# A change to a kernel

A Trainium2 kernel in raw Bass. Each change is traced through the code before it is run; then its result is given, and at the end why.

## The kernel

This version passes the check below. Parts that the changes do not touch are left out, as marked.

~~~python
from contextlib import ExitStack
import concourse.bass as bass
from concourse import mybir
ALU = mybir.AluOpType
ACT = mybir.ActivationFunctionType
AX = mybir.AxisListType
F32 = mybir.dt.float32
F32R = mybir.dt.float32r
F16 = mybir.dt.float16
D = 512
NB = 2
S = 2048
KEYS = 128
# ... lines 14 to 20 stand in the diff
NX = 7
NM = 4
NT = 2
NZ = 3
NO = 8
SQ = 8.0
# ... lines 27 to 45 stand in the diff
            0: [("WO", c - 2, 0)],
            1: [("WO", c - 2, 1)],
            2: [("FF", c - 3, 0)],
# ... lines 49 to 55 stand in the diff
        lates = list(range(base + len(mid), len(fills)))
        items = []
        if 0 <= v - 2 < NS:
            items += [("PT", v - 2, 0), ("PT", v - 2, 1)]
        items += [("G", n) for n in mids]
        if 0 <= v + 1 < NS:
            items += [("S", v + 1, 0), ("S", v + 1, 1)]
        if 0 <= v - 3 < NS:
            items += [("PV", v - 3)]
# ... lines 65 to 83 stand in the diff
            return stack.enter_context(nc.semaphore(name))
        base = 16512
        top = nc.sbuf_usable_end
        stack.enter_context(nc.sbuf_tensor("arena", [128, (top - base) // 4 - 16], F32))
        pos = [base]
        def sb(name, shape, dt, where=None):
            n = 2 if dt == F16 else 4
            for s in shape[1:]:
                n *= s
            n = (n + 31) // 32 * 32
            a = pos[0] if where is None else where
            if where is None:
                pos[0] += n
            assert a + n <= top, (name, a + n, top)
            return nc.alloc_sbuf_tensor_at(name, shape, dt, offset=a), a
        xs, _ = sb("xs", [128, NX, 2, D], F32)
        xtr, _ = sb("xtr", [128, NT, 4, CH], F32)
        xth, _ = sb("xth", [128, 2, 4, CH], F16)
        xtl, _ = sb("xtl", [128, 2, 4, CH], F16)
        srow, _ = sb("srow", [128, 2, CH], F16)
        wz, _ = sb("wz", [128, D], F16)
        stok, _ = sb("stok", [128, 2, 2, 128], F32)
        wqh, _ = sb("wqh", [128, 4, D], F16)
        wql, _ = sb("wql", [128, 4, D], F16)
        woh, _ = sb("woh", [128, 4, D], F16)
# ... lines 109 to 115 stand in the diff
        vs, _ = sb("vs", [128, NB, D], F32)
        ident, _ = sb("ident", [128, 128], F32)
        ms, _ = sb("ms", [128, NM, 2, KEYS], F32)
        zs, _ = sb("zs", [128, NZ, 2, 4, KEYS], F32)
        pt, a_pt = sb("pt", [128, 2, 4, CH], F32)
        rec, a_rec = sb("rec", [128, 2, CH], F32)
        rzb, _ = sb("rzb", [128, 2, 8, 32], F32)
        cn, a_cn = sb("cn", [128, 2, CH], F32)
        ch, a_ch = sb("ch", [128, 2, 4, CH], F16)
        cl, a_cl = sb("cl", [128, 2, 4, CH], F16)
        x1, a_x1 = sb("x1", [128, NO, D], F32)
        x1nh, _ = sb("x1nh", [128, 2, D], F16)
        x1nl, _ = sb("x1nl", [128, 2, D], F16)
        x1h, _ = sb("x1h", [128, 2, 4, 128], F16)
        x1l, _ = sb("x1l", [128, 2, 4, 128], F16)
        mh, _ = sb("mh", [128, 4, D], F16)
        ml, _ = sb("ml", [128, 4, D], F16)
        assert pos[0] == a_x1 + 32768
        tb, _ = sb("tb", [128, 4, D], F32)
        bob, _ = sb("bob", [128, D], F32)
        bfb, _ = sb("bfb", [128, D], F32)
        selh, _ = sb("selh", [128, 128], F16)
        selb, _ = sb("selb", [128, 128], F32)
        bkc, _ = sb("bkc", [128, 4], F32)
        half, _ = sb("half", [128, 2, 2], F32)
        st1, _ = sb("st1", [128, 2, 6], F32)
        ag1, _ = sb("ag1", [128, 2, 2, 2], F32)
        ve1, _ = sb("ve1", [128, 2], F32)
        rs1, _ = sb("rs1", [128, 4, 2], F32)
        h16, _ = sb("h16", [128, 2, 2], F16)
        st2, _ = sb("st2", [128, 2, 6], F32)
        ag2, _ = sb("ag2", [128, 2, 2], F32)
        ve2, _ = sb("ve2", [128, 2], F32)
        rs2, _ = sb("rs2", [128, NO], F32)
        stu, _ = sb("stu", [128, 6], F32)
        agu, _ = sb("agu", [128, 2], F32)
        nmin, _ = sb("nmin", [128, 4, 8], F32)
        nbias, _ = sb("nbias", [128, 4, 8], F32)
        zsum, _ = sb("zsum", [128, 4, 8], F32)
        rz, _ = sb("rz", [128, 4, 8], F32)
        us, a_us = sb("us", [128, 4, D], F32)
# ... lines 157 to 163 stand in the diff
        kl, _ = sb("kl", [128, 4, NB, KEYS], F16)
        lp, _ = sb("lp", [128, 16, 512], F32, a_x1)
        wqs, _ = sb("wqs", [128, 4, D], F32, a_us)
        wos, _ = sb("wos", [128, 4, D], F32, a_wv)
        bank = [stack.enter_context(nc.psum_tensor(f"bank{i}", [128, 512], F32)) for i in range(8)]
        A, PB, CX, G = bank[0:2], bank[2:4], bank[4], bank[5:8]
        d_x = [sem(f"d_x{i}") for i in range(NX)]
        d_m = [sem(f"d_m{i}") for i in range(NM)]
        d_q = [sem(f"d_q{i}") for i in range(2)]
        d_o = [sem(f"d_o{i}") for i in range(NO)]
# ... lines 174 to 180 stand in the diff
        g_done, sc_done, pt_done, pv_done = (sem(n) for n in ("g_done", "sc_done", "pt_done", "pv_done"))
        g_hi, ex_done, pt_copied, ch_done = (sem(n) for n in ("g_hi", "ex_done", "pt_copied", "ch_done"))
        w_hi, rc_done = sem("w_hi"), sem("rc_done")
        h1_done, h2_done, st_done, wz_hi = (sem(n) for n in ("h1_done", "h2_done", "st_done", "wz_hi"))
        g_free, tt_done, eq_done, mn_done = (sem(n) for n in ("g_free", "tt_done", "eq_done", "mn_done"))
        rz_done, cn_done, s1_done, a1_done, s2_done, a2_done, w_lo = (
            sem(n) for n in ("rz_done", "cn_done", "s1_done", "a1_done", "s2_done", "a2_done", "w_lo"))
        u_done, wz_lo, l0_done = sem("u_done"), sem("wz_lo"), sem("l0_done")
        p_l1, p_l2, p_zero = (sem(n) for n in ("p_l1", "p_l2", "p_zero"))
        p_const, p_ms, p_nb, p_cl, p_st, p_xb, p_r2, p_x1b, p_sm, p_l, p_rz = (
            sem(n) for n in ("p_const", "p_ms", "p_nb", "p_cl", "p_st", "p_xb", "p_r2", "p_x1b", "p_sm", "p_l", "p_rz"))
        hi_count = {}
        for n, f in enumerate(fills):
            if f[0] in ("Q", "M", "K", "W1"):
                hi_count[n] = len(hi_count) + 1
# ... lines 196 to 200 left out
        def w_view(w):
            return w.rearrange("(k p) n -> p k n", p=128)
        def stack_head(eng, c, j):
# ... lines 204 to 219 stand in the diff
            def load_x(c):
                if c >= NX:
                    sp.wait_ge(g_free, at["WO", c - NX, 1] + 1)
                sp.dma_start(xs[:, c % NX], x_d[:, c]).then_inc(d_x[c % NX], 16)
            def load_xt(c):
                if c == NT:
                    sp.wait_ge(l0_done, 1)
                elif c > NT:
                    sp.wait_ge(p_l1, c - NT)
                sp.dma_start(xtr[:, c % NT], xt[:, c]).then_inc(d_xt[c % NT], 16)
            def load_mask(c):
                if c >= NM:
                    sp.wait_ge(tt_done, 2 * (4 * (c - NM) + 3) + 2)
                sp.dma_start(ms[:, c % NM], m_d[:, c]).then_inc(d_m[c % NM], 16)
            def stack_q(c):
# ... lines 235 to 241 stand in the diff
                sp.wait_ge(p_l2, n + 1)
                if c >= 1:
                    sp.wait_ge(g_done, at["FF", c - 1, t] + 1)
                for src, dst in ((x1nh, x1h), (x1nl, x1l)):
                    sp.dma_start_transpose(dst[:, t], src[:, t]).then_inc(d_t2[t], 16)
            def store(c, t):
                n = tile_of(c, t)
                sp.wait_ge(g_free, at["FF", c, t] + 1)
# ... lines 250 to 314 stand in the diff
        def _(pe):
            def split_mm(o, pairs):
                mm = []
                for (h, l), (m, n) in pairs:
                    mm += [(h, m), (h, n), (l, m)]
                for i, (a, b) in enumerate(mm):
                    last = pe.matmul(o, a, b, start=(i == 0), stop=(i == len(mm) - 1))
                return last
            def full_mm(o, pairs):
                for i, (a, b) in enumerate(pairs):
                    last = pe.matmul(o, a, b, start=(i == 0), stop=(i == len(pairs) - 1))
                return last
# ... lines 327 to 331 left out
            def fill(n):
                kind, c, *rest = fills[n]
                f = rest[0] if rest else 0
                o = G[n % 3]
                if n >= 3:
                    pe.wait_ge(g_free, n - 2)
                if kind == "CT":
                    if c == 0:
                        pe.wait_ge(d_eye, 16)
                        pe.wait_ge(d_cx, 16)
                    for k in range(4):
# ... lines 343 to 352 stand in the diff
                    last = full_mm(o[:], [(selh[:], w[:, k, :]) for w in (wqh, wql) for k in range(4)] + [(selb[:], bqb[:])])
                elif kind == "ST":
# ... lines 355 to 361 stand in the diff
                    u, dt = divmod(c, 2)
                    pairs = []
                    for part in range(2):
                        for k in range(2):
                            lhs = lp[:, 4 * (2 * u + part), 256 * k + 128 * dt:256 * k + 128 * dt + 128]
                            pairs.append((lhs, tb[:, 2 * part + k, :]))
                    last = full_mm(o[:], pairs)
                elif kind == "M":
                    pe.wait_ge(g_free, at["U", 3] + 1)
# ... lines 371 to 388 stand in the diff
                    pe.wait_ge(w_lo, 4)
                    pe.wait_ge(ch_done, 4 * c + 4)
                    pe.wait_ge(p_cl, 4 * c + 4)
                    g = slice(128 * f, 128 * f + 128)
                    last = split_mm(o[:], [((ch[:, c % 2, k, g], cl[:, c % 2, k, g]), (woh[:, k, :], wol[:, k, :]))
                                           for k in range(4)])
                elif kind == "FF":
                    pe.wait_ge(g_free, at["M", 3] + 1)
                    pe.wait_ge(d_t2[f], 32 * (c + 1))
                    last = split_mm(o[:], [((x1h[:, f, k, :], x1l[:, f, k, :]), (mh[:, k, :], ml[:, k, :]))
                                           for k in range(4)])
                last.then_inc(g_done, 1)
# ... lines 401 to 412 stand in the diff
                last.then_inc(sc_done, 1)
            def turn(s, f):
                n = 2 * s + f
                pe.wait_ge(ex_done, s + 1)
                if n >= 2:
                    pe.wait_ge(pt_copied, n - 1)
                for i in range(2):
                    for t in range(2):
                        a = 256 * i + 128 * t
                        last = pe.transpose(PB[f][:, a:a + 128], zs[:, s % NZ, t, 2 * f + i, :], ident[:])
                last.then_inc(pt_done, 1)
            def weigh(s):
                c, g = divmod(s, 4)
                b = c // (NC // NB)
                pe.wait_ge(pt_copied, 2 * s + 2)
                if s >= 1:
                    pe.wait_ge(cn_done, s)
                else:
                    pe.wait_ge(g_free, at["V", 0] + 1)
                pe.wait_ge(p_rz, s + 1)
                for t in range(2):
                    pe.transpose(CX[:, 256 + 128 * t:384 + 128 * t],
                                 rzb[:, s % 2, 4 * t:4 * t + 4, :], ident[:])
                for j in range(4):
                    h = 32 * (4 * g + j)
# ... lines 438 to 453 stand in the diff
                if c == 0:
                    act.wait_ge(p_zero, 2)
                return act.copy(srow[0:64, c % 2], src[0:64, 256:512])
            def hi(n):
                kind, c, *rest = fills[n]
                if kind == "ST":
                    act.wait_ge(g_done, n + 1)
                    stat_copy(G[n % 3], c).then_inc(st_done, 1)
                if n not in hi_count:
                    return
                f = rest[0] if rest else 0
                src = G[n % 3]
                act.wait_ge(g_done, n + 1)
                if kind == "M":
                    last = act.activation(mh[:, c, :], src[:], ACT.Identity, scale=SO)
# ... lines 469 to 484 stand in the diff
                act.wait_ge(d_xt[c % NT], 16 * (c // NT + 1))
                if c >= 2:
                    act.wait_ge(g_done, at["Q", c - 2, 3] + 1)
                act.copy(xth[:, c % 2], xtr[:, c % NT]).then_inc(h1_done, 1)
            def norm_hi2(c, t):
                n = tile_of(c, t)
                act.wait_ge(g_free, at["WO", c, t] + 1)
# ... lines 492 to 494 left out
            def exps(s, t):
                if t == 0:
                    act.wait_ge(p_nb, s + 1)
                for j in range(4):
                    z = zs[:, s % NZ, t, j, :]
                    i = 4 * t + j
                    last = act.activation(z, z, ACT.Exp, bias=nbias[:, s % 4, i:i + 1], scale=-NEG,
                                          accum_out=zsum[:, s % 4, i:i + 1])
                if t == 1:
                    last.then_inc(ex_done, 1)
# ... lines 505 to 512 left out
            def ctx_hi(s):
                c, g = divmod(s, 4)
                act.wait_ge(cn_done, s + 1)
# ... lines 516 to 530 stand in the diff
                    copy_rec(v - 4)
                if 0 <= v - 1 < NS:
                    exps(v - 1, 0)
                if 0 <= v - 2 < NS:
                    copy_pt(v - 2, 0)
                    copy_pt(v - 2, 1)
                if 0 <= v - 1 < NS:
                    exps(v - 1, 1)
                if 0 <= v - 4 < NS:
                    ctx_hi(v - 4)
                for n in held + mids:
                    hi(n)
                if r == 1 and 0 <= c - 2 < NC:
# ... lines 544 to 558 stand in the diff
                kind, c, *rest = fills[n]
                f = rest[0] if rest else 0
                src = G[n % 3]
                if n in hi_count:
                    dve.wait_ge(g_hi, hi_count[n])
                elif kind == "ST":
                    dve.wait_ge(st_done, c + 1)
# ... lines 566 to 572 stand in the diff
                elif kind == "U":
                    dve.bn_stats(stu[:], src[:]).then_inc(u_done, 1)
# ... lines 575 to 577 left out
                    last = dve.tensor_scalar(us[:, c, :], src[:], agu[:, 0:1], 1.0 / D, ALU.subtract, ALU.mult)
                elif kind == "M":
# ... lines 580 to 589 stand in the diff
                    dve.wait_ge(wz_lo, 1)
                    dve.engine_nop().then_inc(g_free, 1)
                    return
                elif kind == "ST":
                    dve.engine_nop().then_inc(g_free, 1)
                    return
                elif kind == "Q":
                    last = dve.tensor_tensor(ql[:, c % 2, f, :], src[:, 0:256], qh[:, c % 2, f, :], ALU.subtract)
                elif kind == "WO":
# ... lines 599 to 609 left out
                last.then_inc(g_free, 1)
            def mask_mul(s, t):
                n = 2 * s + t
                c = s // 4
                dve.wait_ge(sc_done, n + 1)
                dve.wait_ge(p_ms, c + 1)
                if t == 0 and s >= NZ:
                    dve.wait_ge(pt_done, 2 * (s - NZ) + 2)
                dve.tensor_tensor(zs[:, s % NZ, t], A[n % 2][:].rearrange("p (h k) -> p h k", h=4),
                                  ms[:, c % NM, t, :].unsqueeze(1).broadcast_to([128, 4, KEYS]),
                                  ALU.mult).then_inc(tt_done, 1)
            def zero_to_neg(s):
                z = zs[:, s % NZ].rearrange("p t h k -> p (t h k)")
                dve.wait_ge(tt_done, 2 * s + 2)
                dve.scalar_tensor_tensor(out=z, in0=z, scalar=0.0, in1=z, op0=ALU.is_equal,
                                         op1=ALU.subtract).then_inc(eq_done, 1)
            def least(s):
                dve.wait_ge(eq_done, s + 1)
                dve.tensor_reduce(nmin[:, s % 4, :], zs[:, s % NZ].rearrange("p t h k -> p (t h) k"),
                                  AX.X, ALU.min).then_inc(mn_done, 1)
# ... lines 630 to 632 left out
            def ctx_norm(s):
# ... lines 634 to 636 left out
                dve.tensor_tensor(cn[:, s % 2, :], CX[:, 0:256], rec[:, s % 2, :], ALU.mult).then_inc(cn_done, 1)
            def split_lo0():
                dve.wait_ge(h1_done, 1)
                dve.tensor_tensor(xtl[:, 0], xtr[:, 0], xth[:, 0], ALU.subtract).then_inc(l0_done, 1)
            def stats1(c, t):
# ... lines 642 to 648 left out
                dve.bn_stats(st1[:, t, :], xs[:, c % NX, t, :]).then_inc(s1_done, 1)
            def mean1(c, t):
# ... lines 651 to 656 stand in the diff
                if n >= 2:
                    dve.wait_ge(p_r2, n - 1)
                dve.bn_stats(st2[:, t, :], x1[:, n % NO, :]).then_inc(s2_done, 1)
            def mean2(c, t):
# ... lines 661 to 680 stand in the diff
                if 0 <= v < NS:
                    zero_to_neg(v)
                if 0 <= v - 4 < NS:
                    ctx_norm(v - 4)
                if 0 <= v < NS:
                    least(v)
# ... lines 687 to 693 stand in the diff
                    tasks.append((stats2, mean2, c - 2, 1))
                for stats, _, *ct in tasks:
                    stats(*ct)
                if 0 <= v - 2 < NS:
                    recip(v - 2)
                for _, mean, *ct in tasks:
                    mean(*ct)
                if v in (6, 7):
                    k = slice(2 * (v - 6), 2 * (v - 6) + 2)
                    dve.wait_ge(w_hi, 3)
                    dve.scalar_tensor_tensor(out=wol[:, k], in0=wos[:, k], scalar=SO, in1=woh[:, k],
                                             op0=ALU.mult, op1=ALU.subtract).then_inc(w_lo, 1)
        @block.gpsimd
        def _(pool):
# ... lines 708 to 712 left out
            def stat_cols(c):
                pool.wait_ge(a1_done, 2 * c + 2)
                a = ag1[:, c % 2]
                step(pool.tensor_scalar(ve1[:], a[:, :, 1], EPS, None, ALU.add))
                if c >= 4:
                    pool.wait_ge(p_ms, c - 3)
                pool.tensor_tensor(rs1[:, c % 4], ve1[:], half[:, 0], ALU.pow)
                step(pool.tensor_tensor(a[:, :, 1], ve1[:], half[:, 1], ALU.pow))
                step(pool.tensor_copy(h16[:], a))
                if c >= 2:
                    pool.wait_ge(st_done, c - 1)
                z = stok[:, c % 2, :, 0:64].rearrange("p t (u w) -> p t u w", u=2)[:, :, :, 0:2]
                step(pool.tensor_copy(z, h16[:].unsqueeze(2).broadcast_to([128, 2, 2, 2])))
                pool.tensor_tensor(stok[:, c % 2, :, 2:4], a, h16[:], ALU.subtract).then_inc(p_st, 1)
            def split_lo(c):
                pool.wait_ge(h1_done, c + 1)
                pool.tensor_tensor(xtl[:, c % 2], xtr[:, c % NT], xth[:, c % 2], ALU.subtract).then_inc(p_l1, 1)
            def add_bo(c, t):
                if c == 0 and t == 0:
                    pool.wait_ge(d_bb, 2 * 16)
                pool.wait_ge(a1_done, 2 * c + t + 1)
                z = xs[:, c % NX, t, :]
                pool.tensor_tensor(z, z, bob[:], ALU.add).then_inc(p_xb, 1)
            def rstd2(c, t):
# ... lines 737 to 739 left out
                if n >= NO:
                    pool.wait_ge(g_free, at["FF", (n - NO) // 2, t] + 1)
                pool.tensor_tensor(rs2[:, n % NO:n % NO + 1], ve2[:, t:t + 1], half[:, 0, 0:1], ALU.pow).then_inc(p_r2, 1)
            def norm_lo2(c, t):
                n = tile_of(c, t)
                pool.wait_ge(h2_done, n + 1)
                pool.tensor_tensor(x1nl[:, t], x1[:, n % NO, :], x1nh[:, t], ALU.subtract).then_inc(p_l2, 1)
            def add_bf(c, t):
# ... lines 748 to 752 left out
                pool.tensor_tensor(z, z, bfb[:], ALU.add).then_inc(p_x1b, 1)
            def scale_mask(c):
                pool.wait_ge(d_m[c % NM], 16 * (c // NM + 1))
                pool.wait_ge(p_st, c + 1)
                for t in range(2):
                    z = ms[:, c % NM, t]
                    last = pool.tensor_scalar(z, z, rs1[:, c % 4, t:t + 1], MASK_SCALE, ALU.mult, ALU.mult)
                last.then_inc(p_ms, 1)
            def bias(s):
                pool.wait_ge(mn_done, s + 1)
                if s >= 4:
                    pool.wait_ge(ex_done, s - 3)
                pool.tensor_scalar(nbias[:, s % 4, :], nmin[:, s % 4, :], NEG, None, ALU.mult).then_inc(p_nb, 1)
            def spread(s):
# ... lines 767 to 769 left out
                pool.tensor_copy(rzb[:, s % 2], rz[:, s % 4, :].unsqueeze(2).broadcast_to([128, 8, 32])).then_inc(p_rz, 1)
            def ctx_lo(s):
                c, g = divmod(s, 4)
                pool.wait_ge(ch_done, s + 1)
                pool.tensor_tensor(cl[:, c % 2, g, :], cn[:, s % 2, :], ch[:, c % 2, g, :],
                                   ALU.subtract).then_inc(p_cl, 1)
            def fold(q):
                o1, o2 = ((ALU.add, ALU.add), (ALU.subtract, ALU.add),
                          (ALU.add, ALU.subtract), (ALU.subtract, ALU.subtract))[q]
                pool.wait_ge(d_lp[q], 16)
                for i, (a, b, o) in enumerate(((0, 1, o1), (2, 3, o1), (0, 2, o2))):
                    if i == 2:
                        pool.wait_ge(p_l, 3 * q + 2)
                    a, b = 4 * q + a, 4 * q + b
                    pool.tensor_tensor(lp[:, a, :], lp[:, a, :], lp[:, b, :], o).then_inc(p_l, 1)
            pool.memset(half[:, 0], -0.5).then_inc(p_const, 1)
# ... lines 786 to 801 stand in the diff
                    add_bf(c - 3, 0)
                    add_bf(c - 3, 1)
                if r == 1 and 0 <= c - 2 < NC:
                    rstd2(c - 2, 0)
                if r == 2 and 0 <= c - 2 < NC:
                    rstd2(c - 2, 1)
# ... lines 808 to 829 stand in the diff
    n = D // 2
    k = np.arange(n)
    p, q = k, (D - k) % D
# ... lines 833 to 847 left out
    parts = np.stack([m.reshape(2, 128, n).transpose(1, 0, 2).reshape(128, 2 * n) for m in l1 + l2 + l3 + l4], 1)
    return np.ascontiguousarray(parts)
def select_rows():
    import numpy as np
    sums, pick = np.zeros((128, 128), np.float16), np.zeros((128, 128), np.float32)
    sums[:, [0, 2, 32]] = -1.0
    pick[0, [1, 3, 33]] = SQ
# ... lines 855 to 864 left out
def kernel(x, ctx_1024, mask_Bx1xSxS2_fk0, L0_xattn_wq_w, L0_xattn_wq_b, L0_xattn_wk_w, L0_xattn_wk_b,
# ... lines 866 to 881 left out
    args = [nc.dram_tensor(n, a.shape, mybir.dt.from_np(a.dtype), kind="ExternalInput").ap()
            for n, a in arrays.items()]
    args.append(nc.dram_tensor("out_0", (NB, S, D), F32, kind="ExternalOutput").ap())
# ... lines 885 to 887 left out
~~~

## The check

Each version is built for the chip and then run in the instruction-level simulator with its race detector on. The run must end, and the outputs must be finite and agree with the reference within bounds. A version can fail by a data race, a semaphore race, a deadlock, NaN or inf, wrong values, a read of memory that it has not written, or a refusal by the build. The simulator fills memory that was never written with NaN and refuses most reads of bytes that still belong to an earlier tile.

## Change 1, to the kernel above

~~~diff
--- before.py
+++ after.py
@@ -14,7 +14,7 @@
 CH = 256
 NC = NB * S // CH
 NS = 4 * NC
-V0, V1 = -11, NS + 16
+V0, V1 = 2, NS + 16
 NEG = 1e9
 MASK_SCALE = 1e-9 / 32.0 ** 0.5 / 8.0
 EPS = 1e-5
@@ -27,19 +27,22 @@
 SO = 16.0
 def plan():
     fills, slots, held = [], {}, []
+    lead = [("CT", 0), ("CT", 1), ("K", 0), ("K", 1), ("ST", 0), ("W1", 0), ("Q", 0, 0), ("Q", 0, 1), ("S", 0),
+            ("Q", 0, 2), ("Q", 0, 3), ("S", 1), ("ST", 1), ("Q", 1, 0), ("Q", 1, 1), ("Q", 1, 2), ("S", 2),
+            ("Q", 1, 3)]
+    front = []
+    for f in lead:
+        if f[0] == "S":
+            front += [("S", f[1], 0), ("S", f[1], 1)]
+        else:
+            front.append(("G", len(fills)))
+            fills.append(f)
     early = {
-        -10: [("CT", 0)],
-        -9: [("K", 0)],
-        -8: [("W1", 0), ("ST", 0)],
-        -7: [("Q", 0, 0), ("Q", 0, 1)],
-        -6: [("Q", 0, 2), ("Q", 0, 3)],
-        -5: [("ST", 1), ("V", 0)],
-        -4: [("Q", 1, 0), ("Q", 1, 1)],
-        0: [("Q", 1, 2), ("Q", 1, 3), ("ST", 2)],
-        1: [("CT", 1), ("K", 1)], 2: [("V", 1)],
-        3: [("U", 0)], 4: [("U", 1)], 5: [("U", 2)], 6: [("U", 3)],
-        7: [("M", 0)], 9: [("M", 1)], 10: [("M", 2)], 11: [("M", 3)],
+        2: [("V", 0), ("ST", 2)], 3: [("V", 1)],
+        4: [("U", 0)], 5: [("U", 1)], 6: [("U", 2)], 7: [("U", 3)],
+        8: [("M", 0)], 9: [("M", 1)], 10: [("M", 2)], 11: [("M", 3)],
     }
+    queries = {2: [(2, 0), (2, 1)], 3: [(2, 2)], 4: [(2, 3), (3, 0)], 5: [(3, 1), (3, 2)]}
     for v in range(V0, V1):
         c, r = divmod(v, 4)
         mid = {
@@ -49,7 +52,7 @@
             3: [("FF", c - 3, 1)],
         }[r]
         mid = [f for f in mid if 0 <= f[1] < NC] + early.get(v, [])
-        late = [f for f in [("Q", c + 2, r)] if 2 <= f[1] < NC]
+        late = [("Q",) + f for f in queries.get(v, [divmod(v + 9, 4)]) if f[0] < NC]
         base = len(fills)
         fills += mid + late
         mids = list(range(base, base + len(mid)))
@@ -65,19 +68,19 @@
         items += [("G", n) for n in lates]
         slots[v] = (items, held, mids)
         held = lates
-    return fills, slots
+    return fills, front, slots
 def stats_slot(c, t):
-    return (-10, -7, -4)[c] if c < 3 else 4 * (c - 4) + 2 + t
+    return 4 * (c - 4) + 2 + t
 def small_slot(c):
-    return (-9, -6, -3)[c] if c < 3 else 4 * (c - 3)
+    return 2 if c == 3 else 4 * (c - 3)
 def hi_slot(c):
-    return (-10, -6, -3)[c] if c < 3 else 4 * (c - 3)
+    return 2 if c == 3 else 5 if c == 4 else 4 * (c - 3)
 def lo_slot(c):
-    return (-8, -5, -2)[c] if c < 3 else 4 * (c - 3) + 3
-def bo_slot(c, t):
-    return c + 1 if c < 3 else 4 * (c - 3) + 2 if t == 0 else 4 * (c - 2)
+    return 3 if c == 3 else 4 * (c - 3) + 2
+def bo_slot(c):
+    return c + 5 if c < 5 else 4 * (c - 3) + 3
 def build(nc, x, xt, ctx_in, mask, wq, bq, wk, bk, wv, bv, wo, bo, lparts, tables, bf, eye, sums, pick, out):
-    fills, slots = plan()
+    fills, front, slots = plan()
     at = {f: n for n, f in enumerate(fills)}
     with ExitStack() as stack:
         def sem(name):
@@ -109,7 +112,7 @@
         wol, _ = sb("wol", [128, 4, D], F16)
         qh, _ = sb("qh", [128, 2, 4, CH], F16)
         ql, _ = sb("ql", [128, 2, 4, CH], F16)
-        qs0, _ = sb("qs0", [128, 4, 4, CH], F16)
+        qs0, a_qs = sb("qs0", [128, 4, 4, CH], F16)
         qs1, _ = sb("qs1", [128, 4, 4, CH], F16)
         qs = [qs0, qs1]
         ks, _ = sb("ks", [128, 4, 4, NB, KEYS], F16)
@@ -157,7 +160,8 @@
         wvs, a_wv = sb("wvs", [128, 4, D], F32)
         wks, _ = sb("wks", [128, 4, D], F32, a_pt)
         cxs, _ = sb("cxs", [128, NB, D], F32, a_ch)
-        cxt, _ = sb("cxt", [128, NB, 4, KEYS], F32, a_cl)
+        cxt, _ = sb("cxt", [128, 4, NB, KEYS], F32, a_cl)
+        kbd, _ = sb("kbd", [128, 2, 4, 4, KEYS], F16, a_qs)
         bvb, _ = sb("bvb", [128, D], F32, a_cn)
         bqb, _ = sb("bqb", [128, D], F32, a_rec)
         kh, _ = sb("kh", [128, 4, NB, KEYS], F16)
@@ -174,7 +178,7 @@
         d_eye, d_cx, d_wk, d_wv, d_wo, d_bb = (sem(f"d_{n}") for n in ("eye", "cx", "wk", "wv", "wo", "bb"))
         d_wq = [sem(f"d_wq{i}") for i in range(2)]
         d_b, d_bv, d_tb, d_sel = (sem(f"d_{n}") for n in ("b", "bv", "tb", "sel"))
-        d_ks = [sem(f"d_ks{i}") for i in range(NB)]
+        d_ks, kb_done, p_kz = sem("d_ks"), sem("kb_done"), sem("p_kz")
         d_xt = [sem(f"d_xt{i}") for i in range(NT)]
         d_lp = [sem(f"d_lp{i}") for i in range(4)]
         d_t2 = [sem(f"d_t2{i}") for i in range(2)]
@@ -204,16 +208,18 @@
             for k, src in enumerate((qh, ql, qh)):
                 eng.dma_start(qs[c % 2][32 * k:32 * k + 32, :, j, :],
                               src[32 * j:32 * j + 32, c % 2, :, :]).then_inc(d_q[c % 2], 16)
-        def stack_k(eng, b, parts):
-            for k in parts:
+        def stack_k(eng):
+            for k in range(3):
                 if k == 2:
-                    eng.wait_ge(g_free, at["K", b] + 1)
+                    eng.wait_ge(g_free, at["K", 1] + 1)
                 else:
-                    eng.wait_ge(g_hi, hi_count[at["K", b]])
+                    eng.wait_ge(g_hi, hi_count[at["K", 1]])
                 src = kl if k == 2 else kh
                 for j in range(4):
-                    eng.dma_start(ks[32 * k:32 * k + 32, :, j, b, :],
-                                  src[32 * j:32 * j + 32, :, b, :]).then_inc(d_ks[b], 16)
+                    eng.dma_start(ks[32 * k:32 * k + 32, :, j, :, :],
+                                  src[32 * j:32 * j + 32, :, :, :]).then_inc(d_ks, 16)
+        def row(v):
+            return v.rearrange("(o n) -> o n", o=1).broadcast_to([128, D])
         block = stack.enter_context(nc.Block())
         @block.sync
         def _(sp):
@@ -235,7 +241,7 @@
                 sp.wait_ge(g_free, at["Q", c, 3] + 1)
                 if c >= 2:
                     sp.wait_ge(sc_done, 2 * (4 * (c - 2) + 3) + 2)
-                for j in range(2 if c == 0 else 4):
+                for j in range(4):
                     stack_head(sp, c, j)
             def turn_x1n(c, t):
                 n = tile_of(c, t)
@@ -250,65 +256,58 @@
                 sp.dma_start(o_d[:, n], x1[:, n % NO, :]).then_inc(d_o[n % NO], 16)
             def load_parts(i):
                 sp.dma_start(lp[:, 4 * i:4 * i + 4, :], lparts[:, 4 * i:4 * i + 4, :]).then_inc(d_lp[i], 16)
-            def row(v):
-                return v.rearrange("(o n) -> o n", o=1).broadcast_to([128, D])
             sp.dma_start(cxs[:], ctx_in.rearrange("b k d -> k b d")).then_inc(d_cx, 16)
             sp.dma_start(ident[:], eye).then_inc(d_eye, 16)
+            load_x(0)
             sp.dma_start(wks[:], w_view(wk)).then_inc(d_wk, 16)
             for i in range(2):
                 sp.dma_start(wqs[:, 2 * i:2 * i + 2], w_view(wq)[:, 2 * i:2 * i + 2]).then_inc(d_wq[i], 16)
             load_xt(0)
-            load_x(0)
-            sp.dma_start(bkc[:], bk).then_inc(d_b, 16)
-            sp.dma_start(selh[:], sums).then_inc(d_sel, 16)
-            sp.dma_start(selb[:], pick).then_inc(d_sel, 16)
-            sp.dma_start(bqb[:], row(bq)).then_inc(d_sel, 16)
+            load_mask(0)
+            load_x(1)
             load_xt(1)
-            load_x(1)
+            load_x(2)
             sp.dma_start(wvs[:], w_view(wv)).then_inc(d_wv, 16)
             sp.dma_start(bvb[:], row(bv)).then_inc(d_bv, 16)
-            load_mask(0)
-            load_x(2)
+            load_mask(1)
+            load_parts(0)
+            stack_k(sp)
+            load_xt(2)
             load_x(3)
-            load_parts(0)
-            stack_k(sp, 0, (1, 2))
+            load_parts(1)
+            load_parts(2)
+            load_parts(3)
             sp.dma_start(tb[:], tables).then_inc(d_tb, 16)
-            load_mask(1)
+            load_xt(3)
+            sp.dma_start(bob[:], row(bo)).then_inc(d_bb, 16)
+            sp.dma_start(bfb[:], row(bf)).then_inc(d_bb, 16)
+            load_x(4)
+            load_mask(2)
+            stack_q(1)
+            load_xt(4)
             for v in range(V0, V1):
                 c, r = divmod(v, 4)
-                if v == -5:
-                    load_xt(2)
-                    stack_q(0)
-                    load_xt(3)
-                    load_parts(1)
-                    sp.dma_start(bob[:], row(bo)).then_inc(d_bb, 16)
-                    sp.dma_start(bfb[:], row(bf)).then_inc(d_bb, 16)
-                    load_x(4)
-                    load_parts(2)
-                    load_parts(3)
-                if v == 1:
-                    stack_q(1)
-                if v == 2:
-                    stack_k(sp, 1, (0, 1, 2))
                 if v == 3:
                     sp.wait_ge(g_done, at["V", 1] + 1)
                     sp.dma_start(wos[:], w_view(wo)).then_inc(d_wo, 16)
+                if v == 5:
+                    stack_q(2)
                 if r == 0 and 0 <= c - 3 < NC:
                     turn_x1n(c - 3, 1)
-                if r == 0 and 2 <= c + 2 < NC:
+                if r == 0 and 3 <= c + 2 < NC:
                     load_mask(c + 2)
                 if r == 0 and 0 <= c - 4 < NC:
                     store(c - 4, 1)
-                if r == 0 and 4 <= c + 4 < NC:
+                if r == 0 and 5 <= c + 4 < NC:
                     load_xt(c + 4)
-                if r == 1 and 2 <= c + 1 < NC:
-                    stack_q(c + 1)
                 if r == 3 and 0 <= c - 2 < NC:
                     turn_x1n(c - 2, 0)
                 if r == 3 and 5 <= c + 5 < NC:
                     load_x(c + 5)
                 if r == 3 and 0 <= c - 3 < NC:
                     store(c - 3, 0)
+                if r == 3 and 3 <= c + 2 < NC:
+                    stack_q(c + 2)
             for i in range(NO):
                 sp.wait_ge(d_o[i], 16 * len(range(i, 2 * NC, NO)))
         @block.tensor
@@ -343,10 +342,11 @@
                         last = pe.transpose(o[:, 128 * k:128 * k + 128], cxs[:, c, 128 * k:128 * k + 128], ident[:])
                 elif kind == "K":
                     pe.wait_ge(d_wk, 16)
-                    pe.wait_ge(g_free, at["CT", c] + 1)
-                    for g in range(4):
-                        last = full_mm(o[:, 128 * g:128 * g + 128],
-                                       [(wks[:, k, 128 * g:128 * g + 128], cxt[:, c, k, :]) for k in range(4)])
+                    pe.wait_ge(g_free, at["CT", 1] + 1)
+                    for i in range(2):
+                        g = 128 * (2 * c + i)
+                        last = full_mm(o[:, 256 * i:256 * i + 256],
+                                       [(wks[:, k, g:g + 128], cxt[:, k]) for k in range(4)])
                 elif kind == "W1":
                     pe.wait_ge(d_sel, 3 * 16)
                     pe.wait_ge(w_lo, 2)
@@ -355,7 +355,7 @@
                     last = stat_rows(o, c)
                 elif kind == "V":
                     pe.wait_ge(d_wv, 16)
-                    last = full_mm(o[:], [(cxt[:, c, k, :], wvs[:, k, :]) for k in range(4)])
+                    last = full_mm(o[:], [(cxt[:, k, c, :], wvs[:, k, :]) for k in range(4)])
                 elif kind == "U":
                     pe.wait_ge(p_l, 6 if c < 2 else 12)
                     pe.wait_ge(d_tb, 16)
@@ -371,18 +371,20 @@
                     last = full_mm(o[:], [(us[:, k, 128 * c:128 * c + 128], tb[:, k, :]) for k in range(4)])
                 elif kind == "Q":
                     pe.wait_ge(w_lo, 2)
-                    pe.wait_ge(wz_lo, 1)
                     if c == 0:
                         pe.wait_ge(l0_done, 1)
                     else:
                         pe.wait_ge(p_l1, c)
-                    pe.wait_ge(st_done, c + 1)
                     g = slice(128 * f, 128 * f + 128)
                     mm = []
                     for k in range(4):
                         mm += [(wqh[:, k, g], xth[:, c % 2, k]), (wql[:, k, g], xth[:, c % 2, k]),
                                (wqh[:, k, g], xtl[:, c % 2, k])]
-                    last = full_mm(o[:, 0:256], mm + [(wz[:, g], srow[:, c % 2])])
+                    for i, (a, b) in enumerate(mm):
+                        pe.matmul(o[:, 0:256], a, b, start=(i == 0), stop=False)
+                    pe.wait_ge(wz_lo, 1)
+                    pe.wait_ge(st_done, c + 1)
+                    last = pe.matmul(o[:, 0:256], wz[:, g], srow[:, c % 2], start=False, stop=True)
                     if f == 2 and 3 <= c + 1 < NC:
                         last = stat_rows(o, c + 1)
                 elif kind == "WO":
@@ -401,12 +403,22 @@
             def scores(s, t):
                 n = 2 * s + t
                 c, g = divmod(s, 4)
-                if g == 0 and c % (NC // NB) == 0:
-                    pe.wait_ge(d_ks[c // (NC // NB)], 12 * 16)
-                if g == 0:
-                    pe.wait_ge(d_q[c % 2], 12 * 16 * (c // 2 + 1))
                 if n >= 2:
                     pe.wait_ge(tt_done, n - 1)
+                if c == 0:
+                    pe.wait_ge(kb_done, 8)
+                    pe.wait_ge(g_free, at["Q", 0, g] + 1)
+                    tok = slice(128 * t, 128 * t + 128)
+                    for j in range(4):
+                        last = full_mm(A[n % 2][:, 128 * j:128 * j + 128],
+                                       [(qh[:, 0, g, tok], kbd[:, 0, g, j, :]), (ql[:, 0, g, tok], kbd[:, 0, g, j, :]),
+                                        (qh[:, 0, g, tok], kbd[:, 1, g, j, :])])
+                    last.then_inc(sc_done, 1)
+                    return
+                if s == 4:
+                    pe.wait_ge(d_ks, 12 * 16)
+                if g == 0:
+                    pe.wait_ge(d_q[c % 2], 12 * 16 * ((c + 1) // 2))
                 for j in range(4):
                     last = pe.matmul(A[n % 2][:, 128 * j:128 * j + 128], qs[c % 2][0:96, g, j, 128 * t:128 * t + 128],
                                      ks[0:96, g, j, c // (NC // NB), :], start=True, stop=True)
@@ -438,16 +450,15 @@
                     last = pe.matmul(CX[32 * j:32 * j + 32, 0:256], vs[:, b, h:h + 32],
                                      pt[:, s % 2, j, :], start=True, stop=True)
                 last.then_inc(pv_done, 1)
-            for v in range(V0, V1):
-                for item in slots[v][0]:
-                    if item[0] == "S":
-                        scores(*item[1:])
-                    elif item[0] == "G":
-                        fill(item[1])
-                    elif item[0] == "PT":
-                        turn(*item[1:])
-                    else:
-                        weigh(item[1])
+            for item in front + [i for v in range(V0, V1) for i in slots[v][0]]:
+                if item[0] == "S":
+                    scores(*item[1:])
+                elif item[0] == "G":
+                    fill(item[1])
+                elif item[0] == "PT":
+                    turn(*item[1:])
+                else:
+                    weigh(item[1])
         @block.scalar
         def _(act):
             def stat_copy(src, c):
@@ -469,16 +480,19 @@
                 elif kind == "K":
                     if c == 0:
                         act.wait_ge(d_b, 16)
-                    for g in range(4):
-                        last = act.activation(kh[:, g, c], src[:, 128 * g:128 * g + 128], ACT.Identity,
-                                              bias=bkc[:, g:g + 1])
+                    for i in range(2):
+                        g = 2 * c + i
+                        last = act.activation(kh[:, g].rearrange("p b k -> p (b k)"), src[:, 256 * i:256 * i + 256],
+                                              ACT.Identity, bias=bkc[:, g:g + 1])
                 elif kind == "W1":
                     last = act.copy(wz[:], src[:])
                 elif kind == "Q":
                     if f == 2 and 3 <= c + 1 < NC:
                         stat_copy(src, c + 1).then_inc(st_done, 1)
-                    if f == 0 and c >= 2:
-                        act.wait_ge(d_q[c % 2], 12 * 16 * (c // 2))
+                    if f == 0 and c == 2:
+                        act.wait_ge(sc_done, 8)
+                    if f == 0 and c >= 3:
+                        act.wait_ge(d_q[c % 2], 12 * 16 * ((c - 1) // 2))
                     last = act.copy(qh[:, c % 2, f, :], src[:, 0:256])
                 last.then_inc(g_hi, 1)
             def split_hi(c):
@@ -516,15 +530,34 @@
                 if g == 0 and c >= 2:
                     act.wait_ge(g_done, at["WO", c - 2, 1] + 1)
                 act.copy(ch[:, c % 2, g, :], cn[:, s % 2, :]).then_inc(ch_done, 1)
+            act.dma_start(bkc[:], bk).then_inc(d_b, 16)
+            act.dma_start(selh[:], sums).then_inc(d_sel, 16)
+            act.dma_start(selb[:], pick).then_inc(d_sel, 16)
+            act.dma_start(bqb[:], row(bq)).then_inc(d_sel, 16)
+            for i in range(2):
+                k = slice(2 * i, 2 * i + 2)
+                act.wait_ge(d_wq[i], 16)
+                act.activation(wqh[:, k], wqs[:, k], ACT.Identity, scale=SQ).then_inc(w_hi, 1)
+            hi(at["K", 0])
+            hi(at["K", 1])
+            split_hi(0)
+            hi(at["ST", 0])
+            hi(at["W1", 0])
+            split_hi(1)
+            for f in range(4):
+                hi(at["Q", 0, f])
+            exps(0, 0)
+            hi(at["ST", 1])
+            hi(at["Q", 1, 0])
+            exps(0, 1)
+            hi(at["Q", 1, 1])
+            split_hi(2)
+            hi(at["Q", 1, 2])
+            hi(at["Q", 1, 3])
             for v in range(V0, V1):
                 c, r = divmod(v, 4)
                 held, mids = slots[v][1:]
-                if v == -10:
-                    for i in range(2):
-                        k = slice(2 * i, 2 * i + 2)
-                        act.wait_ge(d_wq[i], 16)
-                        act.activation(wqh[:, k], wqs[:, k], ACT.Identity, scale=SQ).then_inc(w_hi, 1)
-                if v == 4:
+                if v == 5:
                     act.wait_ge(d_wo, 16)
                     act.activation(woh[:], wos[:], ACT.Identity, scale=SO).then_inc(w_hi, 1)
                 if 0 <= v - 4 < NS:
@@ -544,15 +577,9 @@
                     norm_hi2(c - 2, 0)
                 if r == 2 and 0 <= c - 2 < NC:
                     norm_hi2(c - 2, 1)
-                for a in range(NC):
+                for a in range(3, NC):
                     if hi_slot(a) == v:
                         split_hi(a)
-                if v == -9:
-                    stack_k(act, 0, (0,))
-                if v == -6:
-                    act.wait_ge(g_free, at["Q", 0, 3] + 1)
-                    for j in range(2, 4):
-                        stack_head(act, 0, j)
         @block.vector
         def _(dve):
             def lo(n):
@@ -566,7 +593,7 @@
                 else:
                     dve.wait_ge(g_done, n + 1)
                 if kind == "CT":
-                    last = dve.tensor_copy(cxt[:, c], src[:].rearrange("p (k n) -> p k n", k=4))
+                    last = dve.tensor_copy(cxt[:, :, c], src[:].rearrange("p (k n) -> p k n", k=4))
                 elif kind == "V":
                     dve.wait_ge(d_bv, 16)
                     last = dve.tensor_tensor(vs[:, c, :], src[:], bvb[:], ALU.add)
@@ -580,10 +607,12 @@
                     last = dve.scalar_tensor_tensor(out=ml[:, c, :], in0=src[:], scalar=SO, in1=mh[:, c, :],
                                                     op0=ALU.mult, op1=ALU.subtract)
                 elif kind == "K":
-                    for g in range(4):
+                    for i in range(2):
+                        g = 2 * c + i
                         last = dve.scalar_tensor_tensor(
-                            out=kl[:, g, c], in0=src[:, 128 * g:128 * g + 128], scalar=bkc[:, g:g + 1],
-                            in1=kh[:, g, c], op0=ALU.add, op1=ALU.subtract)
+                            out=kl[:, g].rearrange("p b k -> p (b k)"), in0=src[:, 256 * i:256 * i + 256],
+                            scalar=bkc[:, g:g + 1], in1=kh[:, g].rearrange("p b k -> p (b k)"),
+                            op0=ALU.add, op1=ALU.subtract)
                 elif kind == "W1":
                     last = dve.tensor_tensor(wz[32:64], src[32:64], wz[32:64], ALU.subtract)
                     last.then_inc(wz_lo, 1)
@@ -651,6 +680,17 @@
                 n = tile_of(c, t)
                 dve.wait_ge(s1_done, n + 1)
                 dve.bn_aggr(ag1[:, c % 2, t, :], st1[:, t, :]).then_inc(a1_done, 1)
+            def moments(c):
+                for stats in (stats1, mean1):
+                    for t in range(2):
+                        stats(c, t)
+            def spread_k():
+                dve.wait_ge(p_kz, 1)
+                dve.wait_ge(g_free, at["K", 1] + 1)
+                for i, src in enumerate((kh, kl)):
+                    for j in range(4):
+                        q = slice(32 * j, 32 * j + 32)
+                        dve.tensor_copy(kbd[q, i, :, j, :], src[q, :, 0, :]).then_inc(kb_done, 1)
             def stats2(c, t):
                 n = tile_of(c, t)
                 dve.wait_ge(g_free, at["WO", c, t] + 1)
@@ -661,20 +701,41 @@
                 n = tile_of(c, t)
                 dve.wait_ge(s2_done, n + 1)
                 dve.bn_aggr(ag2[:, t, :], st2[:, t, :]).then_inc(a2_done, 1)
+            lo(at["CT", 0])
+            lo(at["CT", 1])
+            moments(0)
+            for i in range(2):
+                k = slice(2 * i, 2 * i + 2)
+                dve.wait_ge(w_hi, i + 1)
+                dve.scalar_tensor_tensor(out=wql[:, k], in0=wqs[:, k], scalar=SQ, in1=wqh[:, k],
+                                         op0=ALU.mult, op1=ALU.subtract).then_inc(w_lo, 1)
+            lo(at["K", 0])
+            lo(at["K", 1])
+            split_lo0()
+            lo(at["ST", 0])
+            spread_k()
+            lo(at["W1", 0])
+            moments(1)
+            lo(at["Q", 0, 0])
+            lo(at["Q", 0, 1])
+            mask_mul(0, 0)
+            mask_mul(0, 1)
+            zero_to_neg(0)
+            least(0)
+            lo(at["Q", 0, 2])
+            lo(at["Q", 0, 3])
+            moments(2)
+            mask_mul(1, 0)
+            mask_mul(1, 1)
+            zero_to_neg(1)
+            lo(at["ST", 1])
+            least(1)
+            for f in range(4):
+                lo(at["Q", 1, f])
+            moments(3)
             for v in range(V0, V1):
                 c, r = divmod(v, 4)
                 held, mids = slots[v][1:]
-                if v == -9:
-                    for stats in (stats1, mean1):
-                        for t in range(2):
-                            stats(0, t)
-                    split_lo0()
-                if v == -10:
-                    for i in range(2):
-                        k = slice(2 * i, 2 * i + 2)
-                        dve.wait_ge(w_hi, i + 1)
-                        dve.scalar_tensor_tensor(out=wql[:, k], in0=wqs[:, k], scalar=SQ, in1=wqh[:, k],
-                                                 op0=ALU.mult, op1=ALU.subtract).then_inc(w_lo, 1)
                 if 0 <= v < NS:
                     mask_mul(v, 0)
                     mask_mul(v, 1)
@@ -687,7 +748,7 @@
                 for n in held + mids:
                     lo(n)
                 tasks = []
-                tasks += [(stats1, mean1, a, t) for a in range(1, NC) for t in range(2) if stats_slot(a, t) == v]
+                tasks += [(stats1, mean1, a, t) for a in range(4, NC) for t in range(2) if stats_slot(a, t) == v]
                 if r == 0 and 0 <= c - 2 < NC:
                     tasks.append((stats2, mean2, c - 2, 0))
                 if r == 1 and 0 <= c - 2 < NC:
@@ -786,16 +847,24 @@
             pool.memset(half[:, 1], 0.5).then_inc(p_const, 1)
             pool.memset(stok[:], 0.0).then_inc(p_zero, 1)
             pool.memset(srow[:], 0.0).then_inc(p_zero, 1)
+            pool.memset(kbd[:], 0.0).then_inc(p_kz, 1)
             pool.wait_ge(p_const, 2)
             pool.wait_ge(p_zero, 2)
+            stat_cols(0)
+            scale_mask(0)
+            stat_cols(1)
+            split_lo(1)
+            bias(0)
+            stat_cols(2)
+            split_lo(2)
+            bias(1)
+            scale_mask(1)
+            fold(0)
             for v in range(V0, V1):
                 c, r = divmod(v, 4)
                 if 0 <= v - 3 < NS:
                     spread(v - 3)
-                for a in range(1, 3):
-                    if lo_slot(a) == v:
-                        split_lo(a)
-                for a in range(NC):
+                for a in range(3, NC):
                     if small_slot(a) == v:
                         stat_cols(a)
                 if r == 1 and 0 <= c - 3 < NC:
@@ -808,22 +877,20 @@
                     norm_lo2(c - 2, 0)
                 if r == 3 and 0 <= c - 2 < NC:
                     norm_lo2(c - 2, 1)
-                if v == -4:
-                    scale_mask(0)
                 if 0 <= v < NS:
                     bias(v)
                 if 0 <= v - 4 < NS:
                     ctx_lo(v - 4)
                 for a in range(NC):
-                    for t in range(2):
-                        if bo_slot(a, t) == v:
-                            add_bo(a, t)
-                if r == 0 and 1 <= c + 1 < NC:
+                    if bo_slot(a) == v:
+                        add_bo(a, 0)
+                        add_bo(a, 1)
+                if r == 0 and 2 <= c + 1 < NC:
                     scale_mask(c + 1)
                 for a in range(3, NC):
                     if lo_slot(a) == v:
                         split_lo(a)
-                for q in {-1: [0], 0: [1], 1: [2], 2: [3]}.get(v, []):
+                for q in {2: [1], 3: [2], 4: [3]}.get(v, []):
                     fold(q)
 def host_layout(wr, wi):
     import numpy as np
~~~

### Trace

1. Hunks in order.
   - V0 goes from -11 to 2.
   - `plan` gains a `lead` list that becomes `front`; `early` changes and `queries` is new.
   - The slot helpers change.
   - `qs0` exposes `a_qs`. `cxt` becomes [128,4,NB,KEYS]. `kbd` [128,2,4,4,128] F16 sits on `qs0`.
   - `d_ks` becomes one semaphore; `kb_done` and `p_kz` are new.
   - `stack_k` copies both batches; `row` moves out of the sync block.
   - SP's load order and `stack_q` slots change.
   - PE: K covers two head groups for both batches, V uses the new `cxt` index, Q waits for its statistics late, chunk 0 scores read `kbd`.
   - ACT, DVE and Pool get straight prologues; `bo_slot` loses t.

2. Fill numbers: CT0=0, CT1=1, K0=2, K1=3, ST0=4, W1=5, Q00..Q03=6..9, ST1=10, Q10..Q13=11..14. At v=2: V0=15, ST2=16, Q20=17, Q21=18. DVE's prologue `lo` calls run 0,1,2,3,4,5,6,7,8,9,10,11..14, so `g_free` equals n+1. ACT's `hi` calls give `g_hi` K0=1, K1=2, W1=3, then the Qs, which matches `hi_count`. The counting closes.

3. Is every query made once? v=2: (2,0),(2,1). v=3: (2,2). v=4: (2,3),(3,0). v=5: (3,1),(3,2). v=6: divmod(15,4)=(3,3). v=7: (4,0). The last is cut by `f[0] < NC`. None is missing or repeated. S0..S2 are in front, and v=2 adds S3, PT0.

4. `kbd` is 2·4·4·128·2 = 8192 bytes; `qs0` is 4·4·256·2 = 8192. Pool zeroes it and increments `p_kz`. DVE waits for `p_kz` 1 and `g_free` 4, then makes eight copies, each incrementing `kb_done`. PE waits for 8. Head j lies in partitions 32j..32j+31 of `kh`, and the copy keeps those partitions, so the full 128-row product keeps head j only. The terms are qh·kh, ql·kh, qh·kl, the same three as the stacked form. Source index b=0 is right for chunk 0. `kl` was written by DVE itself, and the Trainium skill (VectorE page) says a same-engine read needs a semaphore; `g_free` K1+1 is that wait.

5. Who overwrites `kbd`? The first `qs0` user is `stack_q(2)`, with `sc_done` >= 2·3+2 = 8, i.e. all chunk 0 scores. `stack_q(1)` writes `qs1`. Closed.

6. Overwriting `qh[:,0]`, `ql[:,0]`: ACT at (2,0) waits `sc_done` 8, and DVE's `lo` waits for that `g_hi`. For c=3 the wait is 192·1 on `d_q[1]` (stack 1). c=4: 192·1 on `d_q[0]` (stack 2). c=5: 384 (stacks 1, 3). PE: c=1 waits 192, c=2 192, c=3 384, matching. Could a later stack satisfy an earlier wait? `stack_q(3)` waits `sc_done` 16, after `scores(4)` passed its wait, and `g_free` Q33, after ACT's Q30. No.

7. K: `cxt[:, k]` is 256 columns per partition, two slices fill one 2 KiB bank as sequential groups. The transposed contexts of both batches are awaited by `g_free` CT1+1. `kh[:, g]` holds b,k contiguous; ACT and DVE views agree. The moving operand has three dims against a flat output of equal count; a rzb operand of three dims already feeds a flat PE output, though as a transpose input. Slight doubt only. V uses `cxt[:, k, c, :]`, consistent.

8. Does the prologue deadlock?
   - PE S0 needs `kb_done` 8 (DVE after ST0) and `g_free` 7.
   - DVE `mask_mul(0)` needs `sc_done` and `p_ms` 1; Pool's `stat_cols(0)` needs `a1_done` 2 from `moments(0)`.
   - PE S1 needs `tt_done` 2, issued before DVE's `lo` Q02. Q02 and Q03 (n=9 needs `g_free` 7) precede S1 on PE.
   - ACT `exps(0,0)` needs `p_nb` 1; Pool reaches `bias(0)` after `split_lo(1)`, which needs `h1_done` 2 from `split_hi(1)`, issued by ACT before Q00.
   - ST1 needs `p_st` 2, from `moments(1)`.
   - S2 (n=4,5) needs `tt_done` 3, 4, done before DVE's ST1. Q12 (n=13) needs `g_free` 11 = ST1, which needs `st_done` 2 after `exps(0,0)`.
   - `split_hi(2)` needs `load_xt(2)`, which SP issues after K1 and `l0_done`. Pool's `split_lo(2)` and `bias(1)` follow.
   No cycle appears.

9. SP: `load_xt(3)` needs `p_l1` 1; `stack_q(1)` needs `g_free` 15; `load_xt(4)` needs `p_l1` 2. At v=3 it waits for V1's `g_done`; PE's V1 depends on nothing later from SP. `load_x(5)` and onwards occur at r=3. Masks: 0,1,2 early, 3 at v=4. `scale_mask(1)` in the prologue, (2) at v=4. The sequence is complete.

10. Statistics: `stat_rows(3)` in Q22 (v=3) needs `stat_cols(3)` (Pool v=2) and `moments(3)`. `stat_cols(4)` at v=4, used in Q32 at v=5. Middle trip c=5: stats v=6,7; cols v=8; `split_hi` 8; Q(4,2) v=9; `split_lo` 10; Q(5,0) v=11. Generally Q(c,0) is at 4c-9 and `split_lo` one slot before. `srow[:,0]` for c=2 is written after ACT's Q03. The waits of `stats1`, the guard of `ag1` among them, stand in left-out lines. They are unchanged; nothing printed contradicts the new order.

11. Aliases.
   - `pt` over `wks`: `copy_pt(0)` waits `pt_done`, after K on PE; matmuls complete in program order by the Trainium skill (TensorE page).
   - `cn` over `bvb`: V1 is read on DVE at v=3, and at v=4 `zero_to_neg(4)` waits `tt_done` 10, raised by the later `mask_mul(4, 1)`, before `ctx_norm(0)`.
   - `cl` over `cxt`: Pool's write follows `ch_done`, `cn_done`, and DVE's wait on V1's `g_done`. That chain closes because V1 sits in v=3's mids.
   - `us` over `wqs`: U0 at v=4, long after `w_lo` 2.
   - `wos` over `wvs`: explicit V1 wait.
   - x1 region over `lp`: WO00 and M0 follow U3 (v=7) on PE.
   - `rec` over `bqb`: W1 precedes.

12. Folds: 0 in the prologue, 1 at v=2 gives `p_l` 6 for U0 (v=4), 3 at v=4 gives 12 for U2 (v=6). `woh` at ACT v=5, `wol` at v=6,7, WO00 at v=8 wants `w_lo` 4. `add_bo` slots 5,6,7,8,9,11,15,... keep the order of `p_xb`; c=15 is at 51, after stats at 46,47.

13. Steady end: `stack_q(c+2)` at v=4c+3 needs `sc_done` of chunk c (PE slot 4c+2) and Q(c+2,3), PE slot 4c+2, whose `lo` runs at 4c+3. The scores wanting it are at slot 4c+7. `store(c-3,0)` ahead of it on SP needs FF from slot 4c+2. No wait points forward.

14. No fault stands. The riskiest new access is the overlay of `kbd` on `qs0`; `sp.wait_ge(sc_done, 2 * (4 * (c - 2) + 3) + 2)` closes it. The residual doubt lies in the left-out waits and the operand shape of K. The forecast is a pass.

Verdict before the run: it passes the check (chance of passing: 83 in 100).

### Result

The version passed the check. It also gave the right result on a Trainium2 chip.

## Why change 1 passed

A near version read memory that it had not written, or went out of bounds:

~~~text
RuntimeError: Attempt to read data for sbuf tensor kbd_109 (id: 67) accessed memory that's potentially conflicting with
  - kbz_110 (line 101, 
~~~

From that version to this one:

~~~diff
--- before.py
+++ after.py
@@ -163,5 +163,4 @@
         cxt, _ = sb("cxt", [128, 4, NB, KEYS], F32, a_cl)
         kbd, _ = sb("kbd", [128, 2, 4, 4, KEYS], F16, a_qs)
-        kbz, _ = sb("kbz", [128, 2048], F32, a_qs)
         bvb, _ = sb("bvb", [128, D], F32, a_cn)
         bqb, _ = sb("bqb", [128, D], F32, a_rec)
@@ -849,5 +848,5 @@
             pool.memset(stok[:], 0.0).then_inc(p_zero, 1)
             pool.memset(srow[:], 0.0).then_inc(p_zero, 1)
-            pool.memset(kbz[:], 0.0).then_inc(p_kz, 1)
+            pool.memset(kbd[:], 0.0).then_inc(p_kz, 1)
             pool.wait_ge(p_const, 2)
             pool.wait_ge(p_zero, 2)
~~~

Chunk 0 scores contract over all 128 rows against `kbd`, but `spread_k` fills only head j's 32 partitions of each column group j. The other three quarters must be zeros, written before the read and under the name that is read. `pool.memset(kbd[:], 0.0).then_inc(p_kz, 1)` does this. `dve.wait_ge(p_kz, 1)` orders the copies after it, and `pe.wait_ge(kb_done, 8)` orders the matmuls after all eight copies.

The near version zeroed the same place through `kbz`, [128, 2048] F32 at `a_qs`: 8192 bytes per partition, exactly the size of `kbd`. Its zeros were in place and ordered, but they belonged to `kbz`. The message refuses a read of `kbd` that conflicts with `kbz_110`. It does not name the reader; likely it is a PE score matmul, the only printed reader of `kbd`. The rule that bytes belong to the tile that last wrote them comes from the check and this message, not from the Trainium skill. On a chip the bytes would be the same zeros; that version was not run there.

The overlay on `qs0` is safe later because `stack_q(2)` waits for `sc_done` 8, which is all chunk 0 scores.

The trace in hindsight. The forecast was right. Steps 4 and 5 decided it: step 4 names Pool's zeroing of `kbd`, the `p_kz` wait and the eight `kb_done` copies, and step 5 closes the reuse of the bytes by `qs0` with `sc_done` 8. Step 4 did not dwell on the name used by the memset, which is what the near version got wrong. The pass settles step 7's doubt about the operand shape of K, in the simulator and on the chip. Step 10 rested on left-out waits of `stats1`; the simulator run shows no race there.

To carry over. When a change overlays a partly filled operand on another buffer, check who writes the part that the copies leave alone, that the write goes through the same tensor name that is read, and that both writes are awaited before the read and the read before the reuse.
